# Sharing the low-part split of the resident tables between VectorE and GpSimd, with one completion semaphore per table

A Trainium2 kernel in raw Bass, reviewed for correctness before it was run.

## The reference

~~~python
import numpy as np
import jax
import jax.numpy as jnp
def _softmax(x, axis=-1):
    return jax.nn.softmax(x, axis=axis)
def _gelu(x):
    return jax.nn.gelu(x, approximate=True)
def _silu(x):
    return jax.nn.silu(x)
def _sigmoid(x):
    return jax.nn.sigmoid(x)
def _layernorm(x, axis=-1, eps=1e-05):
    m = jnp.mean(x, axis=axis, keepdims=True)
    v = jnp.var(x, axis=axis, keepdims=True)
    return (x - m) / jnp.sqrt(v + eps)
def _scatter_add(tgt, idx, src, axis=0):
    return tgt.at[idx].add(src)
def _segment_sum(src, seg, n):
    return jax.ops.segment_sum(src, seg, n)
kernel_name = 'mk_dlrm_tower_d1_rec_r8_432acd'
def setup_inputs(seed: int=0):
    np.random.seed(seed)
    _w = jnp.asarray
    def _rec_inputs():
        import jax
        import jax.numpy as jnp
        _tk = jax.random.key(seed)
        ids = jnp.stack([jax.random.randint(jax.random.fold_in(_tk, 200 + f), (2048,), 0, v, jnp.int32) for f, v in enumerate([12500, 1250, 12500, 1000, 125000, 12500, 1250, 1250, 1250, 1000, 12500, 1250, 1000, 1250, 1000, 1250, 12500, 12500, 1000, 1250, 1000, 1250, 1000, 1250, 1000, 1250])], axis=1)
        tbl_0 = 0.05 * jax.random.normal(jax.random.fold_in(_tk, 500 + 0), (12500, 128), jnp.float32)
        tbl_1 = 0.05 * jax.random.normal(jax.random.fold_in(_tk, 500 + 1), (1250, 128), jnp.float32)
        tbl_2 = 0.05 * jax.random.normal(jax.random.fold_in(_tk, 500 + 2), (12500, 128), jnp.float32)
        tbl_3 = 0.05 * jax.random.normal(jax.random.fold_in(_tk, 500 + 3), (1000, 128), jnp.float32)
        tbl_4 = 0.05 * jax.random.normal(jax.random.fold_in(_tk, 500 + 4), (125000, 128), jnp.float32)
        tbl_5 = 0.05 * jax.random.normal(jax.random.fold_in(_tk, 500 + 5), (12500, 128), jnp.float32)
        tbl_6 = 0.05 * jax.random.normal(jax.random.fold_in(_tk, 500 + 6), (1250, 128), jnp.float32)
        tbl_7 = 0.05 * jax.random.normal(jax.random.fold_in(_tk, 500 + 7), (1250, 128), jnp.float32)
        tbl_8 = 0.05 * jax.random.normal(jax.random.fold_in(_tk, 500 + 8), (1250, 128), jnp.float32)
        tbl_9 = 0.05 * jax.random.normal(jax.random.fold_in(_tk, 500 + 9), (1000, 128), jnp.float32)
        tbl_10 = 0.05 * jax.random.normal(jax.random.fold_in(_tk, 500 + 10), (12500, 128), jnp.float32)
        tbl_11 = 0.05 * jax.random.normal(jax.random.fold_in(_tk, 500 + 11), (1250, 128), jnp.float32)
        tbl_12 = 0.05 * jax.random.normal(jax.random.fold_in(_tk, 500 + 12), (1000, 128), jnp.float32)
        tbl_13 = 0.05 * jax.random.normal(jax.random.fold_in(_tk, 500 + 13), (1250, 128), jnp.float32)
        tbl_14 = 0.05 * jax.random.normal(jax.random.fold_in(_tk, 500 + 14), (1000, 128), jnp.float32)
        tbl_15 = 0.05 * jax.random.normal(jax.random.fold_in(_tk, 500 + 15), (1250, 128), jnp.float32)
        tbl_16 = 0.05 * jax.random.normal(jax.random.fold_in(_tk, 500 + 16), (12500, 128), jnp.float32)
        tbl_17 = 0.05 * jax.random.normal(jax.random.fold_in(_tk, 500 + 17), (12500, 128), jnp.float32)
        tbl_18 = 0.05 * jax.random.normal(jax.random.fold_in(_tk, 500 + 18), (1000, 128), jnp.float32)
        tbl_19 = 0.05 * jax.random.normal(jax.random.fold_in(_tk, 500 + 19), (1250, 128), jnp.float32)
        tbl_20 = 0.05 * jax.random.normal(jax.random.fold_in(_tk, 500 + 20), (1000, 128), jnp.float32)
        tbl_21 = 0.05 * jax.random.normal(jax.random.fold_in(_tk, 500 + 21), (1250, 128), jnp.float32)
        tbl_22 = 0.05 * jax.random.normal(jax.random.fold_in(_tk, 500 + 22), (1000, 128), jnp.float32)
        tbl_23 = 0.05 * jax.random.normal(jax.random.fold_in(_tk, 500 + 23), (1250, 128), jnp.float32)
        tbl_24 = 0.05 * jax.random.normal(jax.random.fold_in(_tk, 500 + 24), (1000, 128), jnp.float32)
        tbl_25 = 0.05 * jax.random.normal(jax.random.fold_in(_tk, 500 + 25), (1250, 128), jnp.float32)
        _rk = jax.random.fold_in(_tk, 7)
        r_dense_output = -0.000520686 + 1.00062 * jax.random.normal(jax.random.fold_in(_rk, 101), (2048, 128), jnp.float32)
        W_top1 = 0.0405887 * jax.random.normal(jax.random.fold_in(_tk, 801), (607, 512), jnp.float32)
        W_top2 = 0.0441942 * jax.random.normal(jax.random.fold_in(_tk, 802), (512, 256), jnp.float32)
        W_top3 = 0.0625 * jax.random.normal(jax.random.fold_in(_tk, 803), (256, 1), jnp.float32)
        b_top1 = jnp.zeros((512,), jnp.float32)
        b_top2 = jnp.zeros((256,), jnp.float32)
        return (r_dense_output, ids, tbl_0, tbl_1, tbl_2, tbl_3, tbl_4, tbl_5, tbl_6, tbl_7, tbl_8, tbl_9, tbl_10, tbl_11, tbl_12, tbl_13, tbl_14, tbl_15, tbl_16, tbl_17, tbl_18, tbl_19, tbl_20, tbl_21, tbl_22, tbl_23, tbl_24, tbl_25, W_top1, b_top1, W_top2, b_top2, W_top3)
    r_dense_output, ids, tbl_0, tbl_1, tbl_2, tbl_3, tbl_4, tbl_5, tbl_6, tbl_7, tbl_8, tbl_9, tbl_10, tbl_11, tbl_12, tbl_13, tbl_14, tbl_15, tbl_16, tbl_17, tbl_18, tbl_19, tbl_20, tbl_21, tbl_22, tbl_23, tbl_24, tbl_25, W_top1, b_top1, W_top2, b_top2, W_top3 = _rec_inputs()
    def _L0_rec_setup():
        import jax, jax.numpy as jnp
        import numpy as np
        B, NUM_SPARSE, D = (2048, 26, 128)
        key = jax.random.key(seed)
        k1, k2 = jax.random.split(key)
        dense_output = jax.random.normal(k1, (B, D), dtype=jnp.float32)
        embeddings = jax.random.normal(k2, (B, NUM_SPARSE, D), dtype=jnp.float32)
        return {'dense_output': dense_output, 'embeddings': embeddings}
    _L0_rec_all = _L0_rec_setup()
    _L0_rec_in = {k: v for k, v in _L0_rec_all.items() if k in ()}
    del _L0_rec_all
    return {'r_dense_output': r_dense_output, 'ids': ids, 'tbl_0': tbl_0, 'tbl_1': tbl_1, 'tbl_2': tbl_2, 'tbl_3': tbl_3, 'tbl_4': tbl_4, 'tbl_5': tbl_5, 'tbl_6': tbl_6, 'tbl_7': tbl_7, 'tbl_8': tbl_8, 'tbl_9': tbl_9, 'tbl_10': tbl_10, 'tbl_11': tbl_11, 'tbl_12': tbl_12, 'tbl_13': tbl_13, 'tbl_14': tbl_14, 'tbl_15': tbl_15, 'tbl_16': tbl_16, 'tbl_17': tbl_17, 'tbl_18': tbl_18, 'tbl_19': tbl_19, 'tbl_20': tbl_20, 'tbl_21': tbl_21, 'tbl_22': tbl_22, 'tbl_23': tbl_23, 'tbl_24': tbl_24, 'tbl_25': tbl_25, 'W_top1': W_top1, 'b_top1': b_top1, 'W_top2': W_top2, 'b_top2': b_top2, 'W_top3': W_top3}
def reference(r_dense_output, ids, tbl_0, tbl_1, tbl_2, tbl_3, tbl_4, tbl_5, tbl_6, tbl_7, tbl_8, tbl_9, tbl_10, tbl_11, tbl_12, tbl_13, tbl_14, tbl_15, tbl_16, tbl_17, tbl_18, tbl_19, tbl_20, tbl_21, tbl_22, tbl_23, tbl_24, tbl_25, W_top1, b_top1, W_top2, b_top2, W_top3):
    import jax
    import jax.numpy as jnp
    def _L0_rec_ref(dense_output, embeddings):
        import jax, jax.numpy as jnp
        import numpy as np
        B, NUM_SPARSE, D = (2048, 26, 128)
        combined = jnp.concatenate([dense_output[:, None, :], embeddings], axis=1)
        interactions = jnp.einsum('bfd,bgd->bfg', combined, combined)
        F = combined.shape[1]
        iu, ju = jnp.triu_indices(F, k=1)
        interactions_flat = interactions[:, iu, ju]
        return jnp.concatenate([dense_output, interactions_flat], axis=1)
    e = jnp.stack([tbl_0[ids[:, 0]], tbl_1[ids[:, 1]], tbl_2[ids[:, 2]], tbl_3[ids[:, 3]], tbl_4[ids[:, 4]], tbl_5[ids[:, 5]], tbl_6[ids[:, 6]], tbl_7[ids[:, 7]], tbl_8[ids[:, 8]], tbl_9[ids[:, 9]], tbl_10[ids[:, 10]], tbl_11[ids[:, 11]], tbl_12[ids[:, 12]], tbl_13[ids[:, 13]], tbl_14[ids[:, 14]], tbl_15[ids[:, 15]], tbl_16[ids[:, 16]], tbl_17[ids[:, 17]], tbl_18[ids[:, 18]], tbl_19[ids[:, 19]], tbl_20[ids[:, 20]], tbl_21[ids[:, 21]], tbl_22[ids[:, 22]], tbl_23[ids[:, 23]], tbl_24[ids[:, 24]], tbl_25[ids[:, 25]]], axis=1)
    z = _L0_rec_ref(r_dense_output, e)
    z = z.reshape(z.shape[0], -1)
    h = jnp.concatenate([z, r_dense_output], axis=1)
    h = jnp.maximum(h @ W_top1 + b_top1, 0.0)
    h = jnp.maximum(h @ W_top2 + b_top2, 0.0)
    y = h @ W_top3
    return y
_drawn_inputs = setup_inputs
def setup_inputs(seed=0):
    import zlib
    import numpy as np
    out = dict(_drawn_inputs(seed))
    spreads = {'b_top1': (0.0, 0.1), 'b_top2': (0.0, 0.1)}
    factors = {}
    for name, (base, spread) in spreads.items():
        noise = np.random.default_rng([zlib.crc32(name.encode()), seed]).standard_normal(out[name].shape)
        drawn = base * np.exp(spread * noise) if base else spread * noise
        out[name] = jnp.asarray(drawn.astype(out[name].dtype))
    for name, factor in factors.items():
        out[name] = (out[name] * factor).astype(out[name].dtype)
    return out
~~~

## The kernel before

This version passed the check below.

~~~python
import concourse.bass as bass
from concourse import mybir
from contextlib import ExitStack
P = 128
D = 128
GROUP = 4
DUO = 2 * P
HOT_TABLES = ((1000, 8), (1250, 2))
DMA_SCRATCH = 8192
ROWS_P = 125
def dlrm_program(nc, dense_pairs, dense_rows, gather_idx, hot_idx, gathered, small, W1_dense, W1_pairs,
                 b1, W2, b2, w3, out):
    f32, f32r, i32 = mybir.dt.float32, mybir.dt.float32r, mybir.dt.int32
    ALU = mybir.AluOpType
    ACT = mybir.ActivationFunctionType
    batch = out.shape[0]
    DUOS = batch // DUO
    NG, NS = len(gathered), len(small)
    F = 1 + NG + NS
    PAIR = 2
    M = PAIR * (F - 1)
    LANE = P // 2
    MT = LANE + M
    H1, H2 = W1_dense.shape[-1], W2.shape[-1]
    M1, M2 = H1 // P, H2 // P
    PARTS = M1 + M2 + 1
    TILES = 2 * DUOS
    T_GROUPS = TILES * NG // 4
    SLOTS = 5
    G_SIZE = 8
    G_FILLS = DUO // GROUP // G_SIZE
    TILE_J = P // GROUP
    DUO_J = DUO // GROUP
    TILE_FILLS = TILE_J // G_SIZE
    ET_RING = 3
    RING = 4
    ID_RING = 3
    SPREAD_P = ROWS_P // 16 * 16
    BANKS = 5
    TABLE_K = [table.shape[0] // ROWS_P for table in small]
    TABLE_BASE = [sum(TABLE_K[:t]) for t in range(NS)]
    K_KINDS = sorted(set(TABLE_K))
    ROW_BASE = {k: sum(x for x in K_KINDS if x < k) for k in K_KINDS}
    CHUNK_K = 4
    CHUNK_LIST = []
    for t, k in enumerate(TABLE_K):
        pieces = -(-k // CHUNK_K)
        ends = [k * (i + 1) // pieces for i in range(pieces)]
        CHUNK_LIST += [(t, start, end - start) for start, end in zip([0] + ends, ends)]
    CHUNKS = len(CHUNK_LIST)
    HOT_FILLS = -(-NS // 2)
    HEAD_IDS = {1: 1, 3: 2, 5: 3, 7: 4}
    FILL_FIRST = [min(c for c in range(CHUNKS) if CHUNK_LIST[c][0] // 2 == i) for i in range(HOT_FILLS)]
    FILL_LAST = [max(c for c in range(CHUNKS) if CHUNK_LIST[c][0] // 2 == i) for i in range(HOT_FILLS)]
    FIRST = -(-2 * NG // 4) * 4
    LATE = 4
    KP = 3
    PAIRS = KP * P
    TWOS = (F - 1) // 2
    EARLY = TWOS - LATE // 2
    COLUMNS = [range(t, min(t + 4, EARLY)) for t in range(0, EARLY, 4)] + [range(EARLY, TWOS)]
    FIRST_BLOCKS = [(0, 1), (1, 2), (2, 4), (4, 5), (6, 8), (8, 10), (10, 11)]
    LAST_BLOCKS = [(11, 13), (5, 6)]
    block_base, rows_so_far = {}, 0
    for low, high in FIRST_BLOCKS:
        block_base[low, high] = rows_so_far
        rows_so_far += (high - low) * 2 * high
    assert rows_so_far <= P
    rows_so_far = P
    for low, high in LAST_BLOCKS:
        block_base[low, high] = rows_so_far
        rows_so_far += (high - low) * 2 * high
    assert rows_so_far == P + P // 2
    W1_AT, U_AT = range(CHUNKS // 2, CHUNKS // 2 + 5), CHUNKS // 2 + 5
    W1_DENSE, W1_DENSE_END = ("W1", KP), ("W1", KP + 1)
    def columns(d):
        return [("C", d, b) for b in range(len(COLUMNS))]
    def splits(d):
        return [("split", d, i) for i in range(2)]
    def parts(d):
        return [("part", d, p) for p in range(PARTS)]
    HALVES = range(2 * DUOS + 1)
    WEIGHT = {"gram": 3, "hot": 2, "C": 1, "split": 1, "part": 4, "W1": 0}
    def spread(steps, among):
        total, passed, placed, mixed = sum(WEIGHT[x[0]] for x in among), 0, 0, []
        for x in among:
            mixed.append(x)
            passed += WEIGHT[x[0]]
            while placed < len(steps) and (placed + 1) * total <= passed * (len(steps) + 1):
                mixed.append(steps[placed])
                placed += 1
        return mixed + steps[placed:]
    def turns_of(h):
        return [("T", n) for n in range(T_GROUPS) if 4 * n // NG == h]
    def with_W1(steps):
        mixed = []
        for step in steps:
            mixed.append(step)
            if step[0] == "hot" and step[2] in W1_AT:
                mixed.append(("W1", W1_AT.index(step[2])))
        return mixed
    def steps_of(h):
        d, late = divmod(h, 2)
        grams = [("gram", (h - 1) // 2, (h - 1) % 2 * TILE_FILLS + i) for i in range(TILE_FILLS)] if h else []
        if h == TILES:
            rest = parts(DUOS - 2)[M1 + 1:]
            return rest[:1] + grams + rest[1:] + columns(DUOS - 1) + splits(DUOS - 1) + parts(DUOS - 1)
        turns = turns_of(h)
        hots = [("hot", d + late, c) for c in range(CHUNKS)] if d + late < DUOS else []
        if h == 0:
            return hots[:5] + spread(turns, hots[5:])
        hots = hots[:CHUNKS // 2] if late else hots[CHUNKS // 2:]
        left = hots
        if late:
            after = spread(left, parts(d - 1)[:M1]) if d else left
        elif d:
            after = spread(left[:-4], parts(d - 2)[M1:]) if d >= 2 else left[:-4]
            after = (after + columns(d - 1)[0:2] + left[-4:-3] + columns(d - 1)[2:] + left[-3:-2] +
                     splits(d - 1)[0:1] + left[-2:] + splits(d - 1)[1:])
        else:
            after = left
        if h == TILES - 1:
            return grams + spread(turns[:-1], after) + parts(d - 1)[M1:M1 + 1] + turns[-1:]
        return grams + spread(turns, with_W1(after) if h == 2 else after)
    STEPS = [step for h in HALVES for step in steps_of(h)]
    def hot_fill(d, c):
        return ("hot", d, FILL_FIRST[CHUNK_LIST[c][0] // 2])
    def fill_of(step):
        return hot_fill(*step[1:]) if step[0] == "hot" else W1_DENSE if step == W1_DENSE_END else step
    def place_fills():
        ends = {fill_of(step): i for i, step in enumerate(STEPS)}
        ended, used, filled, places = [-1] * BANKS, [0] * BANKS, [0] * BANKS, {}
        for i, step in enumerate(STEPS):
            if step[0] == "gram" or step != fill_of(step):
                continue
            bank = min(range(BANKS), key=lambda x: ended[x])
            assert ended[bank] < i
            filled[bank] += step[0] != "hot"
            places[step] = (bank, used[bank], filled[bank])
            used[bank] += 1
            ended[bank] = ends[step]
        return places
    PLACE = place_fills()
    def feature_and_tile(n, i):
        return (4 * n + i) % NG, (4 * n + i) // NG
    def gram_number(d, i):
        return d * G_FILLS + i
    def chunk_number(d, c):
        return d * CHUNKS + c
    ctx = ExitStack()
    with ctx:
        def sb(name, shape, dt):
            return ctx.enter_context(nc.sbuf_tensor(name, shape, dt))
        def pb(name, shape, dt):
            return ctx.enter_context(nc.psum_tensor(name, shape, dt))
        def sem(name):
            return ctx.enter_context(nc.semaphore(name))
        def sems(name, n):
            return [sem(f"{name}{i}") for i in range(n)]
        E = sb("E", [P, SLOTS, 4, D], f32)
        ET = sb("ET", [P, ET_RING, TILE_J, 2, F, PAIR], f32)
        tab_hi = sb("tab_hi", [P, sum(TABLE_K), D], f32r)
        tab_lo = sb("tab_lo", [P, sum(TABLE_K), D], f32r)
        one_hot = sb("one_hot", [P, RING, CHUNK_K, DUO], f32r)
        gidx = sb("gidx", [P, TILES * NG], i32)
        oidx = sb("oidx", [P, ID_RING, 2, DUO], i32)
        row_int = sb("row_int", [P, sum(K_KINDS)], i32)
        ident = sb("ident", [P, P], f32)
        stacked = sb("stacked", [P, DUO_J], f32)
        second = sb("second", [P, 1], f32)
        S = sb("S", [P, 2, F - 1, DUO_J], f32)
        ZH = sb("ZH", [P, KP * H1 + 2 * H1], f32)
        U = ZH[:, M1 * DUO:M1 * DUO + GROUP * 2 * P].rearrange("p (v r) -> p v r", v=GROUP)
        h1 = ZH[:, 0:M1 * DUO].rearrange("p (m n) -> p m n", m=M1)
        Zp = sb("Zp", [P, 2, KP, DUO], f32r)
        Zp_hi, Zp_lo = Zp[:, 0], Zp[:, 1]
        w1p_hi, w1p_lo = sb("w1p_hi", [P, KP, H1], f32r), sb("w1p_lo", [P, KP, H1], f32r)
        Zd = sb("Zd", [P, DUO], f32)
        dense = sb("dense", [P, 2, DUO], f32)
        w1d_hi, w1d_lo = sb("w1d_hi", [P, H1], f32r), sb("w1d_lo", [P, H1], f32r)
        Zd_hi, Zd_lo = sb("Zd_hi", [P, DUO], f32r), sb("Zd_lo", [P, DUO], f32r)
        h2 = sb("h2", [P, M2, DUO], f32)
        w2 = sb("w2", [P, M1, H2], f32)
        w3s = sb("w3s", [P, M2], f32)
        b1s, b2s = sb("b1s", [P, M1], f32), sb("b2s", [P, M2], f32)
        Y = sb("Y", [1, DUO], f32)
        psB = [pb(f"psB{i}", [P, 512], f32) for i in range(BANKS)]
        psR = pb("psR", [P, 512], f32)
        psG = [pb(f"psG{i}", [P, 512], f32) for i in range(2)]
        raw_ET = ET[:, ET_RING - 1].rearrange("p j h f s -> p (j h f s)")
        raw_S, raw_w2 = S[:, :, :, :].rearrange("p a f j -> p (a f j)"), w2[:, :, :].rearrange("p k n -> p (k n)")
        raw_places = [(raw_ET, 0), (raw_ET, 1), (raw_ET, 2), (ZH, 0), (ZH, 1),
                      (raw_S, 0), (raw_S, 1), (raw_w2, 0), (raw_S[:, 2 * TABLE_K[0] * D:], 0), (raw_ET, 0)]
        VIA_PSUM = sum(k * D <= 2 * 512 for k in TABLE_K)
        REUSED = NS - 1
        def raw_table(h):
            tile, i = raw_places[h]
            return tile[0:ROWS_P, i * TABLE_K[h] * D:(i + 1) * TABLE_K[h] * D]
        def raw_pieces(h):
            return [(psG[i][0:ROWS_P, :], slice(i * 512, (i + 1) * 512)) for i in range(2)]
        def table_rows(tab, h):
            return tab[0:ROWS_P, TABLE_BASE[h]:TABLE_BASE[h] + TABLE_K[h]].rearrange("p k d -> p (k d)")
        raw_w1p = ZH[:, 0:KP * H1].rearrange("p (k n) -> p k n", k=KP)
        raw_w1d = ZH[:, KP * H1:].rearrange("p (a n) -> p a n", a=2)
        gidx_in = sems("gidx_in", 2)
        dense_in = sems("dense_in", 2)
        Zd_in = sem("Zd_in")
        oidx_in = sems("oidx_in", ID_RING)
        dense_out = sem("dense_out")
        table_in = sems("table_in", NS)
        w1d_in, w1p_in, weights_in = sem("w1d_in"), sem("w1p_in"), sem("weights_in")
        gathered_in = sems("gathered_in", SLOTS)
        Y_out = sem("Y_out")
        zeroed, ident_ready, row_id_ready = sem("zeroed"), sem("ident_ready"), sem("row_id_ready")
        stacked_ready, U_cleared = sem("stacked_ready"), sem("U_cleared")
        row_int_ready, second_ready = sem("row_int_ready"), sem("second_ready")
        hi_ready, raw_ready, lo_ready = sem("hi_ready"), sem("raw_ready"), sem("lo_ready")
        w1d_ready, w1p_hi_ready, w1d_hi_ready = sem("w1d_ready"), sem("w1p_hi_ready"), sem("w1d_hi_ready")
        Zd_hi_ready, Zd_lo_ready = sem("Zd_hi_ready"), sem("Zd_lo_ready")
        Zp_hi_ready = sem("Zp_hi_ready")
        bank_full, bank_out = sems("bank_full", BANKS), sems("bank_out", BANKS)
        G_full, G_first, G_out = sems("G_full", 2), sems("G_first", 2), sems("G_out", 2)
        G_cleared = sem("G_cleared")
        hot_full, hot_used = sems("hot_full", RING), sems("hot_used", RING)
        def wait_count(eng, sem_, count):
            if count > 0:
                eng.wait_ge(sem_, count)
        def wait_full(eng, fill):
            bank, _, filled = PLACE[fill]
            eng.wait_ge(bank_full[bank], filled)
            return psB[bank], bank_out[bank]
        def wait_empty(eng, fill):
            bank, used, _ = PLACE[fill]
            wait_count(eng, bank_out[bank], used)
            return psB[bank], bank_full[bank]
        def wait_out(eng, fill):
            bank, used, _ = PLACE[fill]
            eng.wait_ge(bank_out[bank], used + 1)
        def wait_W1(eng):
            for i in range(KP + 1):
                wait_out(eng, ("W1", i))
        def load_oidx(queue, n):
            d, first = n // HOT_FILLS, n % HOT_FILLS * 2
            many = min(2, NS - first)
            queue.dma_start(oidx[:, n % ID_RING, 0:many].rearrange("p t n -> p (t n)"),
                            hot_idx[d, first * DUO:(first + many) * DUO].partition_broadcast(P)
                            ).then_inc(oidx_in[n % ID_RING], 16)
        def load_next_oidx(queue, n):
            if n >= ID_RING:
                d, fill = divmod(n - ID_RING, HOT_FILLS)
                m = chunk_number(d, FILL_LAST[fill])
                queue.wait_ge(hot_full[m % RING], m // RING + 1)
            load_oidx(queue, n)
        block = ctx.enter_context(nc.Block())
        @block.gpsimd
        def _(pool):
            for k in K_KINDS:
                nc.gpsimd.iota(row_int[:, ROW_BASE[k]:ROW_BASE[k] + k], pattern=[[1, k]], base=0,
                               channel_multiplier=k).then_inc(row_int_ready, 1)
            nc.gpsimd.memset(ident[:, :], 0.0).then_inc(zeroed, 1)
            pool.wait_ge(zeroed, 1)
            nc.gpsimd.affine_select(out=ident[:, :], in_=ident[:, :], compare_op=ALU.not_equal,
                                    fill=1.0, base=0, pattern=[[-1, P]],
                                    channel_multiplier=1).then_inc(ident_ready, 1)
            pool.wait_ge(ident_ready, 1)
            pool.wait_ge(gidx_in[0], 16)
            for n in range(T_GROUPS):
                if n == FIRST // 4:
                    pool.wait_ge(gidx_in[1], 16)
                if n >= SLOTS:
                    wait_full(pool, ("T", n - SLOTS))
                for i in range(4):
                    nc.gpsimd.indirect_dma_start(
                        E[:, n % SLOTS, i, :], None, gathered[feature_and_tile(n, i)[0]],
                        bass.IndirectOffsetOnAxis(ap=gidx[:, 4 * n + i:4 * n + i + 1], axis=0),
                    ).then_inc(gathered_in[n % SLOTS], 16)
        @block.sync
        def _(sp):
            def load_dense(d):
                sp.dma_start(dense[:, d % 2], dense_pairs[d]).then_inc(dense_in[d % 2], 16)
            def load_table(h):
                rows = small[h].rearrange("(p k) d -> p (k d)", k=TABLE_K[h])
                if h == REUSED:
                    sp.wait_ge(raw_ready, 2)
                for part in (slice(0, SPREAD_P), slice(SPREAD_P, ROWS_P)):
                    sp.dma_start(raw_table(h)[part], rows[part]).then_inc(table_in[h], 16)
            def store_rows(d):
                wait_out(sp, ("part", d, PARTS - 1))
                sp.dma_start(out[d * DUO:(d + 1) * DUO].rearrange("(a n) o -> a (n o)", a=1),
                             Y[:, :]).then_inc(Y_out, 16)
            sp.dma_start(gidx[:, 0:FIRST], gather_idx[:, 0:FIRST]).then_inc(gidx_in[0], 16)
            load_oidx(sp, 0)
            for h in range(NS):
                load_table(h)
                if h == 2:
                    load_dense(0)
                if h in HEAD_IDS:
                    load_next_oidx(sp, HEAD_IDS[h])
            sp.dma_start(gidx[:, FIRST:], gather_idx[:, FIRST:]).then_inc(gidx_in[1], 16)
            load_dense(1)
            def load_weights():
                sp.wait_ge(lo_ready, NS)
                sp.dma_start(raw_w1p, W1_pairs.rearrange("(k p) n -> p k n", k=KP)).then_inc(w1p_in, 16)
                sp.dma_start(raw_w1d, W1_dense.rearrange("a p n -> p a n")).then_inc(w1d_in, 16)
                sp.dma_start(w2[:, :, :], W2.rearrange("(k p) n -> p k n", p=P)).then_inc(weights_in, 16)
                sp.dma_start(b1s[:, :], b1).then_inc(weights_in, 16)
                sp.dma_start(b2s[:, :], b2).then_inc(weights_in, 16)
                sp.dma_start(w3s[:, :], w3).then_inc(weights_in, 16)
                sp.dma_start(Zd[:, :], dense_rows[0]).then_inc(Zd_in, 16)
            for h in HALVES:
                for step in steps_of(h):
                    if step == ("hot", 0, FILL_LAST[HOT_FILLS + 1 - ID_RING]):
                        load_weights()
                    elif step[0] == "gram" and step[2] == G_FILLS - 1 and step[1] + 2 < DUOS:
                        sp.wait_ge(dense_out, step[1] + 1)
                        load_dense(step[1] + 2)
                    elif step[0] == "part" and step[2] == PARTS - 1:
                        store_rows(step[1])
            sp.wait_ge(Y_out, 16 * DUOS)
        @block.tensor
        def _(pe):
            def turn_gathered(n):
                pe.wait_ge(gathered_in[n % SLOTS], 64 * (n // SLOTS + 1))
                bank, full = wait_empty(pe, ("T", n))
                for i in range(4):
                    turned = nc.tensor.transpose(bank[:, i * P:(i + 1) * P],
                                                 E[:, n % SLOTS, i, :], ident[:, :])
                turned.then_inc(full, 1)
            def hot_chunk(d, c):
                m, bank = chunk_number(d, c), psB[PLACE[hot_fill(d, c)][0]]
                t, k0, many = CHUNK_LIST[c]
                if c in FILL_FIRST:
                    wait_empty(pe, hot_fill(d, c))
                if d == 0 and k0 == 0:
                    pe.wait_ge(hi_ready, t + 1)
                pe.wait_ge(hot_full[m % RING], m // RING + 1)
                for tab in (tab_hi, tab_lo):
                    if d == 0 and k0 == 0 and tab is tab_lo:
                        pe.wait_ge(lo_ready, t + 1)
                    for i in range(many):
                        product = nc.tensor.matmul(
                            bank[:, t % 2 * DUO:(t % 2 + 1) * DUO], tab[0:ROWS_P, TABLE_BASE[t] + k0 + i, :],
                            one_hot[0:ROWS_P, m % RING, i, :],
                            start=(k0 + i == 0 and tab is tab_hi),
                            stop=(k0 + i == TABLE_K[t] - 1 and tab is tab_lo))
                product.then_inc(hot_used[m % RING], 1)
            def wait_ET(tile):
                last = {}
                for fill in ([("T", n) for n in range(tile * NG // 4, ((tile + 1) * NG - 1) // 4 + 1)] +
                             [("hot", tile // 2, c) for c in FILL_FIRST]):
                    bank, used, _ = PLACE[fill]
                    last[bank] = max(last.get(bank, 0), used + 1)
                for bank, count in last.items():
                    pe.wait_ge(bank_out[bank], count)
                pe.wait_ge(dense_out, tile // 2 + 1)
            def gram_fill(d, i):
                g, tile = gram_number(d, i), 2 * d + i // TILE_FILLS
                if i % TILE_FILLS == 0:
                    wait_ET(tile)
                wait_count(pe, G_out[g % 2], g // 2)
                for a in range(G_SIZE):
                    j = i % TILE_FILLS * G_SIZE + a
                    for q in range(GROUP // PAIR):
                        two = ET[:, tile % ET_RING, j, q].rearrange("p f s -> p (f s)")
                        gram = nc.tensor.matmul(psG[g % 2][q * LANE:q * LANE + M, a * M:(a + 1) * M],
                                                two[:, 0:M], two[:, PAIR:], start=True, stop=True)
                gram.then_inc(G_full[g % 2], 1)
            def turn_columns(d, b):
                if b == 0:
                    for g in (gram_number(d, G_FILLS - 2), gram_number(d, G_FILLS - 1)):
                        pe.wait_ge(G_out[g % 2], g // 2 + 1)
                bank, full = wait_empty(pe, ("C", d, b))
                for i, t in enumerate(COLUMNS[b]):
                    two = S[0:MT, d % 2, 2 * t:2 * t + 2, :].rearrange("p f j -> p (f j)")
                    turned = nc.tensor.transpose(bank[:, i * P:i * P + MT], two, ident[0:MT, 0:MT])
                turned.then_inc(full, 1)
            def turn_pairs(d, i):
                last = {}
                for b in range(len(COLUMNS))[:-1] if i == 0 else range(len(COLUMNS))[-1:]:
                    bank, used, _ = PLACE["C", d, b]
                    last[bank] = used + 1
                for bank, count in last.items():
                    pe.wait_ge(bank_out[bank], count)
                bank, full = wait_empty(pe, ("split", d, i))
                for v in range(GROUP):
                    if i == 0:
                        turned = nc.tensor.transpose(bank[:, v * P:(v + 1) * P], U[:, v, 0:P], ident[:, :])
                        continue
                    turned = nc.tensor.matmul(bank[:, v * DUO_J:(v + 1) * DUO_J], U[:, v, P:], stacked[:, :],
                                              start=True, stop=True)
                turned.then_inc(full, 1)
            def perceptron_part(d, p):
                bank, full = wait_empty(pe, ("part", d, p))
                def written(other):
                    wait_out(pe, ("part", d, other))
                if p < M1:
                    cols = slice(p * P, (p + 1) * P)
                    if p == 0:
                        pe.wait_ge(Zd_lo_ready, d + 1)
                    for w, z in ((w1d_hi, Zd_hi), (w1d_hi, Zd_lo), (w1d_lo, Zd_hi)):
                        nc.tensor.matmul(bank[:, 0:DUO], w[:, cols], z[:, :],
                                         start=(w is w1d_hi and z is Zd_hi), stop=False)
                    for kp in range(KP):
                        if p == 0:
                            wait_out(pe, ("split", d, kp // 2))
                        for w, z in ((w1p_hi, Zp_hi), (w1p_hi, Zp_lo), (w1p_lo, Zp_hi)):
                            layer = nc.tensor.matmul(bank[:, 0:DUO], w[:, kp, cols], z[:, kp, :],
                                                     start=False, stop=(kp == KP - 1 and w is w1p_lo))
                elif p < M1 + M2:
                    cols = slice((p - M1) * P, (p - M1 + 1) * P)
                    for q in range(M1):
                        if p == M1:
                            written(q)
                        layer = nc.tensor.matmul(bank[:, 0:DUO], w2[:, q, cols], h1[:, q, :],
                                                 start=(q == 0), stop=(q == M1 - 1))
                else:
                    for q in range(M2):
                        written(M1 + q)
                        layer = nc.tensor.matmul(bank[0:1, 0:DUO], w3s[:, q:q + 1], h2[:, q, :],
                                                 start=(q == 0), stop=(q == M2 - 1))
                layer.then_inc(full, 1)
            pe.wait_ge(ident_ready, 1)
            pe.wait_ge(stacked_ready, 1)
            for h in HALVES:
                if h == 1:
                    pe.wait_ge(G_cleared, 2)
                if h == 3:
                    pe.wait_ge(weights_in, 16 * 4)
                    wait_W1(pe)
                for step in steps_of(h):
                    if step[0] == "T":
                        turn_gathered(step[1])
                    elif step[0] == "hot":
                        hot_chunk(step[1], step[2])
                    elif step[0] == "gram":
                        gram_fill(step[1], step[2])
                    elif step[0] == "C":
                        turn_columns(*step[1:])
                    elif step[0] == "split":
                        turn_pairs(*step[1:])
                    elif step[0] == "part":
                        perceptron_part(*step[1:])
        def gram_samples(g, q):
            return psG[g % 2][0:MT, 0:G_SIZE * M].rearrange("p (a f s) -> p f a s", a=G_SIZE, s=PAIR)[:, :, :, q]
        def gram_rows(d, i):
            return S[0:MT, d % 2, :, i * G_SIZE:(i + 1) * G_SIZE]
        def on_scalar(b):
            return b % 2 == 0
        def empty_columns(eng, d, b):
            bank, emptied = wait_full(eng, ("C", d, b))
            def copy(sides, low, high, base):
                at, n = low - COLUMNS[b][0], high - low
                turned = bank[sides, at * P:(at + n) * P].rearrange(
                    "p (t h f s) -> p h s t f", t=n, h=2, s=PAIR)[:, :, :, :, 0:2 * high]
                rows = U[sides, :, base:base + n * 2 * high].rearrange("p (h s) (t f) -> p h s t f", h=2, t=n)
                return nc.scalar.copy(rows, turned) if eng is nc.scalar else nc.vector.tensor_copy(rows, turned)
            for low, high in FIRST_BLOCKS:
                if low in COLUMNS[b]:
                    copied = copy(slice(0, P), low, high, block_base[low, high])
            for low, high in LAST_BLOCKS:
                if low in COLUMNS[b]:
                    copy(slice(0, DUO_J), low, high, block_base[low, high])
                    copied = copy(slice(DUO_J, P), low, high, block_base[low, high] + DUO_J)
            copied.then_inc(emptied, 1)
        def pairs_as_rows(d, i):
            bank = psB[PLACE["split", d, i][0]]
            if i == 0:
                return bank[:, :].rearrange("p (v k j) -> p k v j", v=GROUP, k=2)
            return bank[:, 0:DUO].rearrange("p (k v j) -> p k v j", k=1, v=GROUP)
        def rows_of(split, i):
            return split[:, 0:2 if i == 0 else KP].rearrange("p k (v j) -> p k v j", v=GROUP)[:, 2 * i:]
        def empty_part(eng, d, p):
            bank, emptied = wait_full(eng, ("part", d, p))
            if p == PARTS - 1:
                if d:
                    eng.wait_ge(Y_out, 16 * d)
                done = nc.scalar.copy(Y[:, :], bank[0:1, 0:DUO])
            else:
                bias = b1s[:, p:p + 1] if p < M1 else b2s[:, p - M1:p - M1 + 1]
                dst = h1[:, p, :] if p < M1 else h2[:, p - M1, :]
                if eng is nc.scalar:
                    done = nc.scalar.activation(dst, bank[:, 0:DUO], ACT.Relu, bias=bias)
                else:
                    done = nc.vector.tensor_scalar(dst, bank[:, 0:DUO], bias, 0.0, ALU.add, ALU.max)
            done.then_inc(emptied, 1)
        @block.scalar
        def _(act):
            def round_table(h):
                act.wait_ge(table_in[h], 32)
                nc.scalar.copy(table_rows(tab_hi, h), raw_table(h)).then_inc(hi_ready, 1)
                if h < VIA_PSUM:
                    wait_count(act, lo_ready, h)
                    for place, cols in raw_pieces(h):
                        copied = nc.scalar.copy(place, raw_table(h)[:, cols])
                    copied.then_inc(raw_ready, 1)
            def round_pair_weights(i):
                act.wait_ge(w1p_in, 16)
                nc.scalar.copy(w1p_hi[:, i, :], raw_w1p[:, i, :]).then_inc(w1p_hi_ready, 1)
                bank, full = wait_empty(act, ("W1", i))
                nc.scalar.copy(bank[:, :], raw_w1p[:, i, :]).then_inc(full, 1)
            def bring_dense_weights():
                act.wait_ge(w1d_in, 16)
                bank, full = wait_empty(act, W1_DENSE)
                nc.scalar.copy(bank[:, :], raw_w1d[:, 0, :]).then_inc(full, 1)
            def round_dense_weights():
                act.wait_ge(w1d_ready, 1)
                nc.scalar.copy(w1d_hi[:, :], psB[PLACE[W1_DENSE][0]][:, :]).then_inc(w1d_hi_ready, 1)
            def features(tile, f, n):
                return ET[:, tile % ET_RING].rearrange("p j h f s -> p f j h s")[:, f:f + n]
            def empty_gathered(n):
                bank, emptied = wait_full(act, ("T", n))
                if 4 * n % (2 * NG) < 4:
                    place_dense(4 * n // (2 * NG))
                for tile in sorted({feature_and_tile(n, i)[1] for i in range(4)}):
                    places = [i for i in range(4) if feature_and_tile(n, i)[1] == tile]
                    i, many = places[0], len(places)
                    copied = nc.scalar.copy(
                        features(tile, 1 + feature_and_tile(n, i)[0], many),
                        bank[:, i * P:(i + many) * P].rearrange(
                            "p (f j h s) -> p f j h s", f=many, h=2, s=PAIR))
                copied.then_inc(emptied, 1)
            def place_dense(d):
                act.wait_ge(dense_in[d % 2], 16 * (d // 2 + 1))
                for half in range(2):
                    placed = nc.scalar.copy(ET[:, (2 * d + half) % ET_RING, :, :, 0],
                                            dense[:, d % 2, half * P:(half + 1) * P].rearrange(
                                                "p (j h s) -> p j h s", h=2, s=PAIR))
                placed.then_inc(dense_out, 1)
            def empty_hot(d, c):
                m, bank = chunk_number(d, c), PLACE[hot_fill(d, c)][0]
                act.wait_ge(hot_used[m % RING], m // RING + 1)
                first = CHUNK_LIST[c][0] // 2 * 2
                many = min(2, NS - first)
                for half in range(2):
                    copied = nc.scalar.copy(
                        features(2 * d + half, 1 + NG + first, many),
                        psB[bank][:, 0:many * DUO].rearrange(
                            "p (f t j h s) -> p t f j h s", f=many, t=2, h=2, s=PAIR)[:, half])
                copied.then_inc(bank_out[bank], 1)
            def empty_gram_first(d, i):
                g = gram_number(d, i)
                act.wait_ge(G_full[g % 2], g // 2 + 1)
                nc.scalar.copy(gram_rows(d, i), gram_samples(g, 0)).then_inc(G_first[g % 2], 1)
            def round_pairs(d, i):
                if i == 0 and d:
                    wait_full(act, ("part", d - 1, M1 - 1))
                if i == 0:
                    act.wait_ge(Zd_in, 16 * (d + 1))
                    nc.scalar.copy(Zd_hi[:, :], Zd[:, :]).then_inc(Zd_hi_ready, 1)
                wait_full(act, ("split", d, i))
                nc.scalar.copy(rows_of(Zp_hi, i), pairs_as_rows(d, i)).then_inc(Zp_hi_ready, 1)
            def load_Zd(d):
                wait_full(act, ("part", d - 1, M1 - 1))
                act.dma_start(Zd[:, :], dense_rows[d]).then_inc(Zd_in, 16)
            for h in range(2):
                round_table(h)
            rounded_tables = 2
            for h in HALVES:
                if h == 1:
                    act.wait_ge(lo_ready, NS)
                if h == 3:
                    act.wait_ge(weights_in, 16 * 4)
                    wait_W1(act)
                for step in steps_of(h):
                    if step[0] == "T":
                        empty_gathered(step[1])
                    elif step[0] == "hot":
                        if step[1] == 0 and step[2] % 2 == 0 and rounded_tables < NS:
                            round_table(rounded_tables)
                            rounded_tables += 1
                        if step[2] in FILL_LAST:
                            empty_hot(step[1], step[2])
                            n = step[1] * HOT_FILLS + FILL_LAST.index(step[2]) + ID_RING
                            if max(HEAD_IDS.values()) < n < DUOS * HOT_FILLS:
                                load_next_oidx(act, n)
                    elif step[0] == "W1" and step[1] < KP:
                        round_pair_weights(step[1])
                    elif step == W1_DENSE:
                        bring_dense_weights()
                    elif step == W1_DENSE_END:
                        round_dense_weights()
                    elif step[0] == "gram":
                        empty_gram_first(step[1], step[2])
                    elif step[0] == "C" and on_scalar(step[2]):
                        if step[1:] == (0, 0):
                            act.wait_ge(U_cleared, 1)
                        empty_columns(nc.scalar, *step[1:])
                    elif step[0] == "split":
                        round_pairs(*step[1:])
                    elif step[0] == "part" and step[2] % 2 == 0:
                        empty_part(nc.scalar, *step[1:])
                        if step[2] == M1 and step[1] + 1 < DUOS:
                            load_Zd(step[1] + 1)
        @block.vector
        def _(dve):
            def build_one_hot(m):
                d, c = m // CHUNKS, m % CHUNKS
                t, k0, many = CHUNK_LIST[c]
                n = d * HOT_FILLS + t // 2
                if c in FILL_FIRST:
                    dve.wait_ge(oidx_in[n % ID_RING], 16 * (n // ID_RING + 1))
                wait_count(dve, hot_used[m % RING], m // RING)
                row = ROW_BASE[TABLE_K[t]] + k0
                ids = oidx[0:ROWS_P, n % ID_RING, t % 2, :].unsqueeze(1).to_broadcast([ROWS_P, many, DUO])
                rows = psR[0:ROWS_P, row:row + many].unsqueeze(2).to_broadcast([ROWS_P, many, DUO])
                nc.vector.tensor_tensor(one_hot[0:ROWS_P, m % RING, 0:many], ids, rows,
                                        ALU.is_equal).then_inc(hot_full[m % RING], 1)
            def split_table(h):
                dve.wait_ge(hi_ready, h + 1)
                if h >= VIA_PSUM:
                    nc.vector.tensor_tensor(table_rows(tab_lo, h), raw_table(h), table_rows(tab_hi, h).bitcast(f32),
                                            ALU.subtract).then_inc(lo_ready, 1)
                    return
                dve.wait_ge(raw_ready, h + 1)
                for place, cols in raw_pieces(h):
                    split = nc.vector.tensor_tensor(table_rows(tab_lo, h)[:, cols], place,
                                                    table_rows(tab_hi, h)[:, cols].bitcast(f32), ALU.subtract)
                split.then_inc(lo_ready, 1)
            def clear_G():
                dve.wait_ge(lo_ready, NS)
                for psum in psG:
                    nc.vector.memset(psum[:, :], 0.0).then_inc(G_cleared, 1)
            def split_pair_weights(i):
                bank, emptied = wait_full(dve, ("W1", i))
                dve.wait_ge(w1p_hi_ready, i + 1)
                nc.vector.tensor_tensor(w1p_lo[:, i, :], bank[:, :], w1p_hi[:, i, :].bitcast(f32),
                                        ALU.subtract).then_inc(emptied, 1)
            def add_dense_weights():
                bank, _ = wait_full(dve, W1_DENSE)
                nc.vector.tensor_tensor(bank[:, :], bank[:, :], raw_w1d[:, 1, :], ALU.add).then_inc(w1d_ready, 1)
            def split_dense_weights():
                bank, emptied = psB[PLACE[W1_DENSE][0]], bank_out[PLACE[W1_DENSE][0]]
                dve.wait_ge(w1d_hi_ready, 1)
                nc.vector.tensor_tensor(w1d_lo[:, :], bank[:, :], w1d_hi[:, :].bitcast(f32),
                                        ALU.subtract).then_inc(emptied, 1)
            def clear_U():
                wait_W1(dve)
                nc.vector.memset(U[:, :, :], 0.0).then_inc(U_cleared, 1)
                dve.wait_ge(U_cleared, 1)
            def empty_gram(d, i):
                g = gram_number(d, i)
                dve.wait_ge(G_first[g % 2], g // 2 + 1)
                mine = second[0:MT, :].bitcast(i32).unsqueeze(2).to_broadcast([MT, F - 1, G_SIZE])
                nc.vector.copy_predicated(gram_rows(d, i), mine, gram_samples(g, 1)).then_inc(G_out[g % 2], 1)
            def split_pairs(d, i):
                if i == 0:
                    dve.wait_ge(Zd_hi_ready, d + 1)
                    nc.vector.tensor_tensor(Zd_lo[:, :], Zd[:, :], Zd_hi[:, :].bitcast(f32),
                                            ALU.subtract).then_inc(Zd_lo_ready, 1)
                dve.wait_ge(Zp_hi_ready, 2 * d + i + 1)
                split = nc.vector.tensor_tensor(rows_of(Zp_lo, i), pairs_as_rows(d, i),
                                                rows_of(Zp_hi, i).bitcast(f32), ALU.subtract)
                split.then_inc(bank_out[PLACE["split", d, i][0]], 1)
            dve.wait_ge(ident_ready, 1)
            nc.vector.tensor_reduce(second[:, :], ident[:, :].rearrange("p (x s) -> p x s", s=PAIR)[:, :, 1],
                                    mybir.AxisListType.X, ALU.add).then_inc(second_ready, 1)
            nc.vector.tensor_tensor(stacked[:, :], ident[:, 0:DUO_J], ident[:, DUO_J:],
                                    ALU.add).then_inc(stacked_ready, 1)
            dve.wait_ge(second_ready, 1)
            dve.wait_ge(row_int_ready, len(K_KINDS))
            nc.vector.tensor_copy(psR[:, 0:sum(K_KINDS)], row_int[:, :]).then_inc(row_id_ready, 1)
            dve.wait_ge(row_id_ready, 1)
            for m in range(RING):
                build_one_hot(m)
                if m % 2:
                    split_table(m // 2)
            built_tables = 2
            for h in HALVES:
                for step in steps_of(h):
                    if step[0] == "hot":
                        m = chunk_number(step[1], step[2]) + RING
                        if m < DUOS * CHUNKS:
                            build_one_hot(m)
                        if step[1:] == (1, U_AT):
                            clear_U()
                        if step[1] == 0 and step[2] % 2 == 0 and built_tables < VIA_PSUM:
                            split_table(built_tables)
                            built_tables += 1
                        for i in range(VIA_PSUM, NS):
                            if step[1:] == (0, 2 * i - 3):
                                split_table(i)
                        if step[1:] == (0, 2 * NS - 4):
                            clear_G()
                    elif step[0] == "W1" and step[1] < KP:
                        split_pair_weights(step[1])
                    elif step == W1_DENSE:
                        add_dense_weights()
                    elif step == W1_DENSE_END:
                        split_dense_weights()
                    elif step[0] == "gram":
                        empty_gram(step[1], step[2])
                    elif step[0] == "C" and not on_scalar(step[2]):
                        empty_columns(nc.vector, *step[1:])
                    elif step[0] == "split":
                        split_pairs(*step[1:])
                    elif step[0] == "part" and step[2] % 2 == 1:
                        empty_part(nc.vector, *step[1:])
_TABLES = 26
def kernel(**inputs):
    import numpy as _np
    import concourse.bacc as _bacc
    from concourse import mybir as _mybir
    from concourse.bass_utils import run_bass_kernel_spmd as _run
    x = {name: _np.asarray(a) for name, a in inputs.items()}
    batch = x["ids"].shape[0]
    small = [t for rows, many in HOT_TABLES
             for t in [t for t in range(_TABLES) if x[f"tbl_{t}"].shape[0] == rows][:many]]
    gathered = [t for t in range(_TABLES) if t not in small]
    duos = batch // DUO
    ids = x["ids"].reshape(duos, GROUP, 2, 32, _TABLES).transpose(0, 2, 3, 1, 4)
    ids = ids.reshape(duos, 2, P, _TABLES)
    gather_idx = ids[:, :, :, gathered].transpose(2, 0, 1, 3).reshape(P, duos * len(gathered) * 2)
    hot_idx = ids[:, :, :, small].reshape(duos, DUO, len(small)).transpose(0, 2, 1)
    dense = x["r_dense_output"].reshape(duos, DUO, D)
    dense_rows = dense.transpose(0, 2, 1)
    dense_pairs = dense.reshape(duos, GROUP, DUO // GROUP, D).transpose(0, 3, 2, 1).reshape(duos, D, DUO)
    order = [0] + [1 + t for t in gathered + small]
    F = len(order)
    first = _np.cumsum([0] + [F - 1 - a for a in range(F)])
    W1 = x["W_top1"]
    rows = [[], []]
    for blocks in (((0, 1), (1, 2), (2, 4), (4, 5), (6, 8), (8, 10), (10, 11)), ((11, 13), (5, 6))):
        for low, high in blocks:
            for t in range(low, high):
                for f in range(2 * high):
                    for side in range(2):
                        c = 1 + 2 * t + side
                        a, b = sorted((order[f], order[c]))
                        rows[side].append(W1[128 + int(first[a]) + b - a - 1] if f < c else _np.zeros_like(W1[0]))
        if len(rows[0]) <= 128:
            for side in rows:
                side.extend(_np.zeros_like(W1[0]) for _ in range(128 - len(side)))
    rows = rows[0][:128] + rows[1][:128] + rows[0][128:] + rows[1][128:]
    arrays = {
        "dense_pairs": dense_pairs,
        "dense_rows": dense_rows,
        "gather_idx": gather_idx,
        "hot_idx": hot_idx.reshape(duos, len(small) * DUO),
        "W1_dense": _np.stack([W1[:128], W1[-128:]]),
        "W1_pairs": _np.stack(rows),
        "b1": x["b_top1"].reshape(-1, 128).T,
        "W2": x["W_top2"],
        "b2": x["b_top2"].reshape(-1, 128).T,
        "w3": x["W_top3"].reshape(-1, 128).T,
    }
    for t in range(_TABLES):
        arrays[f"tbl_{t}"] = x[f"tbl_{t}"]
    arrays = {name: _np.ascontiguousarray(a) for name, a in arrays.items()}
    nc = _bacc.Bacc("TRN2", target_bir_lowering=False, num_devices=1,
                    dynamic_dma_scratch_size=DMA_SCRATCH)
    aps = {name: nc.dram_tensor(name, a.shape, _mybir.dt.from_np(a.dtype), kind="ExternalInput").ap()
           for name, a in arrays.items()}
    out = nc.dram_tensor("out", (batch, 1), _mybir.dt.float32, kind="ExternalOutput").ap()
    dlrm_program(nc, aps["dense_pairs"], aps["dense_rows"], aps["gather_idx"], aps["hot_idx"],
                 [aps[f"tbl_{t}"] for t in gathered], [aps[f"tbl_{t}"] for t in small],
                 aps["W1_dense"], aps["W1_pairs"], aps["b1"], aps["W2"], aps["b2"], aps["w3"], out)
    result = _run(nc, [arrays], core_ids=[0])
    return result.results[0]["out"]
~~~

## The change

Each of the ten small tables is kept as a rounded high part and a low remainder for the one-hot matmuls. The change moves the remainder of tables 3 to 7 onto GpSimd, placed between its first gathers, so VectorE can build one-hot chunks sooner and ScalarE need not stage those tables through PSUM. Tables 0 to 2 still go through PSUM on VectorE, and tables 8 and 9 are still subtracted directly from SBUF there. Because two engines now finish tables in no fixed order, the single `lo_ready` counter becomes one semaphore per table.

~~~diff
--- before.py
+++ after.py
@@ -190,9 +190,11 @@
         raw_ET = ET[:, ET_RING - 1].rearrange("p j h f s -> p (j h f s)")
         raw_S, raw_w2 = S[:, :, :, :].rearrange("p a f j -> p (a f j)"), w2[:, :, :].rearrange("p k n -> p (k n)")
         raw_places = [(raw_ET, 0), (raw_ET, 1), (raw_ET, 2), (ZH, 0), (ZH, 1),
                       (raw_S, 0), (raw_S, 1), (raw_w2, 0), (raw_S[:, 2 * TABLE_K[0] * D:], 0), (raw_ET, 0)]
-        VIA_PSUM = sum(k * D <= 2 * 512 for k in TABLE_K)
+        VIA_PSUM = 3
+        POOL_SPLITS = {3: (3,), 4: (4, 5, 6, 7)}
+        DIRECT = (8, 9)
         REUSED = NS - 1
         def raw_table(h):
             tile, i = raw_places[h]
             return tile[0:ROWS_P, i * TABLE_K[h] * D:(i + 1) * TABLE_K[h] * D]
@@ -213,9 +215,9 @@
         Y_out = sem("Y_out")
         zeroed, ident_ready, row_id_ready = sem("zeroed"), sem("ident_ready"), sem("row_id_ready")
         stacked_ready, U_cleared = sem("stacked_ready"), sem("U_cleared")
         row_int_ready, second_ready = sem("row_int_ready"), sem("second_ready")
-        hi_ready, raw_ready, lo_ready = sem("hi_ready"), sem("raw_ready"), sem("lo_ready")
+        hi_ready, raw_ready, lo_ready = sem("hi_ready"), sem("raw_ready"), sems("lo_ready", NS)
         w1d_ready, w1p_hi_ready, w1d_hi_ready = sem("w1d_ready"), sem("w1p_hi_ready"), sem("w1d_hi_ready")
         Zd_hi_ready, Zd_lo_ready = sem("Zd_hi_ready"), sem("Zd_lo_ready")
         Zp_hi_ready = sem("Zp_hi_ready")
         bank_full, bank_out = sems("bank_full", BANKS), sems("bank_out", BANKS)
@@ -235,8 +237,11 @@
             return psB[bank], bank_full[bank]
         def wait_out(eng, fill):
             bank, used, _ = PLACE[fill]
             eng.wait_ge(bank_out[bank], used + 1)
+        def wait_tables(eng):
+            for low in lo_ready:
+                eng.wait_ge(low, 1)
         def wait_W1(eng):
             for i in range(KP + 1):
                 wait_out(eng, ("W1", i))
         def load_oidx(queue, n):
@@ -273,8 +278,12 @@
                     nc.gpsimd.indirect_dma_start(
                         E[:, n % SLOTS, i, :], None, gathered[feature_and_tile(n, i)[0]],
                         bass.IndirectOffsetOnAxis(ap=gidx[:, 4 * n + i:4 * n + i + 1], axis=0),
                     ).then_inc(gathered_in[n % SLOTS], 16)
+                for h in POOL_SPLITS.get(n, ()):
+                    pool.wait_ge(hi_ready, h + 1)
+                    nc.gpsimd.tensor_tensor(table_rows(tab_lo, h), raw_table(h),
+                                            table_rows(tab_hi, h).bitcast(f32), ALU.subtract).then_inc(lo_ready[h], 1)
         @block.sync
         def _(sp):
             def load_dense(d):
                 sp.dma_start(dense[:, d % 2], dense_pairs[d]).then_inc(dense_in[d % 2], 16)
@@ -298,9 +307,9 @@
                     load_next_oidx(sp, HEAD_IDS[h])
             sp.dma_start(gidx[:, FIRST:], gather_idx[:, FIRST:]).then_inc(gidx_in[1], 16)
             load_dense(1)
             def load_weights():
-                sp.wait_ge(lo_ready, NS)
+                wait_tables(sp)
                 sp.dma_start(raw_w1p, W1_pairs.rearrange("(k p) n -> p k n", k=KP)).then_inc(w1p_in, 16)
                 sp.dma_start(raw_w1d, W1_dense.rearrange("a p n -> p a n")).then_inc(w1d_in, 16)
                 sp.dma_start(w2[:, :, :], W2.rearrange("(k p) n -> p k n", p=P)).then_inc(weights_in, 16)
                 sp.dma_start(b1s[:, :], b1).then_inc(weights_in, 16)
@@ -335,9 +344,9 @@
                     pe.wait_ge(hi_ready, t + 1)
                 pe.wait_ge(hot_full[m % RING], m // RING + 1)
                 for tab in (tab_hi, tab_lo):
                     if d == 0 and k0 == 0 and tab is tab_lo:
-                        pe.wait_ge(lo_ready, t + 1)
+                        pe.wait_ge(lo_ready[t], 1)
                     for i in range(many):
                         product = nc.tensor.matmul(
                             bank[:, t % 2 * DUO:(t % 2 + 1) * DUO], tab[0:ROWS_P, TABLE_BASE[t] + k0 + i, :],
                             one_hot[0:ROWS_P, m % RING, i, :],
@@ -488,9 +497,10 @@
             def round_table(h):
                 act.wait_ge(table_in[h], 32)
                 nc.scalar.copy(table_rows(tab_hi, h), raw_table(h)).then_inc(hi_ready, 1)
                 if h < VIA_PSUM:
-                    wait_count(act, lo_ready, h)
+                    if h:
+                        act.wait_ge(lo_ready[h - 1], 1)
                     for place, cols in raw_pieces(h):
                         copied = nc.scalar.copy(place, raw_table(h)[:, cols])
                     copied.then_inc(raw_ready, 1)
             def round_pair_weights(i):
@@ -556,9 +566,9 @@
                 round_table(h)
             rounded_tables = 2
             for h in HALVES:
                 if h == 1:
-                    act.wait_ge(lo_ready, NS)
+                    wait_tables(act)
                 if h == 3:
                     act.wait_ge(weights_in, 16 * 4)
                     wait_W1(act)
                 for step in steps_of(h):
@@ -608,17 +618,18 @@
             def split_table(h):
                 dve.wait_ge(hi_ready, h + 1)
                 if h >= VIA_PSUM:
                     nc.vector.tensor_tensor(table_rows(tab_lo, h), raw_table(h), table_rows(tab_hi, h).bitcast(f32),
-                                            ALU.subtract).then_inc(lo_ready, 1)
+                                            ALU.subtract).then_inc(lo_ready[h], 1)
                     return
                 dve.wait_ge(raw_ready, h + 1)
                 for place, cols in raw_pieces(h):
                     split = nc.vector.tensor_tensor(table_rows(tab_lo, h)[:, cols], place,
                                                     table_rows(tab_hi, h)[:, cols].bitcast(f32), ALU.subtract)
-                split.then_inc(lo_ready, 1)
+                split.then_inc(lo_ready[h], 1)
             def clear_G():
-                dve.wait_ge(lo_ready, NS)
+                for h in range(VIA_PSUM):
+                    dve.wait_ge(lo_ready[h], 1)
                 for psum in psG:
                     nc.vector.memset(psum[:, :], 0.0).then_inc(G_cleared, 1)
             def split_pair_weights(i):
                 bank, emptied = wait_full(dve, ("W1", i))
@@ -675,9 +686,9 @@
                             clear_U()
                         if step[1] == 0 and step[2] % 2 == 0 and built_tables < VIA_PSUM:
                             split_table(built_tables)
                             built_tables += 1
-                        for i in range(VIA_PSUM, NS):
+                        for i in DIRECT:
                             if step[1:] == (0, 2 * i - 3):
                                 split_table(i)
                         if step[1:] == (0, 2 * NS - 4):
                             clear_G()
~~~

## The check

The check is the build for the chip, then a run in the instruction-level simulator with its race detector on. The run must end, and the outputs must be finite and agree with the reference within bounds. The ways it can end:

A. it passes
B. a data race: two accesses to the same memory (SBUF, PSUM or DRAM) that nothing orders, a PSUM bank conflict among them
C. a semaphore race: a wait that different increments can meet, or an increment or clear that is not ordered with a wait and can change what the wait sees
D. deadlock or hang: instructions wait on each other for ever, whether the build finds the cycle, the simulator stops, or the run times out
E. NaN or inf turns up in an output or on the way
F. wrong values: finite, but they differ from the reference by more than the check allows
G. a read of memory that was never written or still holds another tile's data, or an access out of bounds
H. the build refuses the kernel: no space, an operand or instruction that the hardware rules do not allow, or a check of the builder such as low-precision accumulation
I. the chip stops the program with an error

## The review, before the run

Sizes: NS = 10, NG = 16, `TABLE_K` = eight 8s and two 10s. CHUNKS = 22, and table t ≤ 7 owns chunks 2t and 2t+1.

**Coverage.** `VIA_PSUM = 3` gives tables 0 and 1 in the DVE prologue and table 2 at hot step 0. `POOL_SPLITS` gives 3, 4, 5, 6, 7. `DIRECT` gives 8 at c = 13 and 9 at c = 15. Each table is split once, so each `lo_ready[h]` gets exactly one increment and every wait is for 1. Sharing one counter between Pool and DVE would have been ambiguous; that is gone. `hi_ready` is still raised only by ScalarE, in table order, so `h + 1` names table h.

**Deadlock, the main suspicion.**
- Pool issues gathers 0 to 3 and waits `hi_ready` ≥ 4. It then issues gather 4 and waits for 5, 6, 7 and 8. Its first wait on PE's turns is at n = 5.
- ScalarE rounds table 3 at c = 2, 4 at c = 4, 5 at c = 6, 6 at c = 8 and 7 at c = 10.
- `spread` over 17 hot steps puts T0 after c = 8, T1 after c = 11, T2 after c = 15 and T3 after c = 18.
- ScalarE blocks on T0 before it rounds table 7. T0 on PE follows chunk 8, which needs `lo_ready[4]`. Pool delivers that after `hi_ready` ≥ 5 and before it waits for 8. T0's gathers are already issued, so there is no cycle.
- `empty_hot(0, 7)` needs table 3's split, which needs only c = 2. T1 needs table 5, rounded at c = 6.
- DVE at c = 13 waits for chunk 13 (table 6, from Pool), then `hi_ready` ≥ 9 from c = 12. At c = 15 it waits for 10, from c = 14. Both are reachable.
- SP's waits before tables 6 to 9 (`hot_full[3]` ≥ 1, then 2, and `raw_ready` ≥ 2) depend only on tables 0 and 1.

**Pool's reads.** `raw_table(h)` arrives by DMA. ScalarE waits `table_in[h]` ≥ 32, copies, and raises `hi_ready`, which Pool waits on. `tab_hi` is ordered by the same increment. Tables 3 to 7 lie in `ZH`, `raw_S` and `raw_w2`. Table 9 reuses only `raw_ET`, over tables 0 and 1, still guarded by `raw_ready` ≥ 2.

**Reuse of raw space.**
- `ZH` and `w2` are overwritten by `load_weights`, which calls `wait_tables(sp)` over all ten semaphores.
- `S` and ET slot 2 are first written by ScalarE from h = 1, after `wait_tables(act)`.
- DVE's `copy_predicated` into `S` follows through `G_first`.
- The memset of `U` over table 4's place follows `wait_W1`, which descends from the weight DMA.

**PSUM.** `psG` stages only tables 0 to 2. ScalarE waits `lo_ready[h - 1]` before refilling it. `clear_G` waits for the first three only, which is now enough, and PE waits `G_cleared` ≥ 2. Pool touches no PSUM, as the Trainium skill's "PSUM — Partial Sum Buffer" requires.

**PE.** `hi_ready` ≥ t + 1 and `lo_ready[t]` ≥ 1 before the first low matmul cover both operands. Later chunks and duos follow in PE order. Pool and DVE write disjoint rows of `tab_lo`.

**Pool against itself.** Per the Trainium skill's "GPSIMD Engine Reference", consecutive Pool instructions do not order its cores. These splits read nothing another Pool instruction wrote.

**Resources and numerics.** Nine more semaphores make about 80 in total, against the 256 on the core, of which some are reserved. SBUF is unchanged. The subtraction is the same fp32 operation into the same float32r output, on 125 partitions from partition 0. Port contention with DVE costs only time.

**Least trust:** `nc.gpsimd.tensor_tensor` writing a float32r tile that feeds matmuls. The form is proven here on VectorE, not on GpSimd. A builder rule about that dtype on Pool, or different rounding there, would be the way to fail. No rule shown forbids it, and slightly different rounding of a remainder would barely move the result.

A 0.86, B 0.04, C 0.01, D 0.02, E 0.005, F 0.015, G 0.01, H 0.035, I 0.005

Forecast: A.

## The result

The version passed the check. It also gave the right result on a Trainium2 chip.

## Why

The version built, ran to the end with the race detector on, and gave the right result on the chip. What follows reads the code for the reasons. None of the slips named here was run.

**One semaphore per table.** Tables 0, 1, 2, 8 and 9 are split by VectorE and tables 3 to 7 by GpSimd. Each passes once through one `.then_inc(lo_ready[h], 1)`, and PE waits with `pe.wait_ge(lo_ready[t], 1)`.

The old single counter would have been wrong here. GpSimd's split of table 7 waits for `hi_ready` ≥ 8 (ScalarE, hot step 10). VectorE's split of table 8 waits for 9 (hot step 12). Nothing orders the first before the second. If table 8 finished first, a shared count would reach 8 with table 7 unfinished, and PE's old wait for table 7, `t + 1`, would be met.

`hi_ready` can stay one counter because only ScalarE raises it, in table order.

**Where the splits sit among the gathers.** In GpSimd's code, tables 3 and 4 to 7 come after gather groups 3 and 4. Group 5 comes next, and there `wait_full(pool, ("T", n - SLOTS))` waits for T0. In PE's code T0 follows chunk 8, and chunks 6 and 8 are the first to need `lo_ready[3]` and `lo_ready[4]`. All GpSimd needs for these two is tables 3 and 4 rounded at hot steps 2 and 4, so there is no cycle. With key 5 for table 4, GpSimd would wait at group 5 for T0 while PE waited at chunk 8, before T0, for the split placed after that wait.

The other side has a limit too. ScalarE empties T0 after hot step 8 and rounds table 7 at hot step 10. Had table 7's split stood before gather group 0, GpSimd would wait there for that rounding, which in ScalarE's code comes behind the wait for a T0 whose data was never requested.

**The raw copies have a new, later reader.** Tables 3 to 7 lie in `ZH`, `S` and `w2`, and GpSimd now reads them there. SP overwrites `ZH` and `w2` only after `wait_tables(sp)`. ScalarE first writes `S`, and the last slot of `ET`, in h = 1, after `wait_tables(act)`. Both calls wait on all ten semaphores. In this code table 9's semaphore already follows GpSimd's splits: before `split_table(9)` VectorE builds chunk 19's one-hot, which waits for PE to finish chunk 15, and PE has by then waited for `lo_ready[3]` to `lo_ready[7]`. Waiting on all ten keeps the reuse from resting on that chain.

GpSimd's own reads are safe. `pool.wait_ge(hi_ready, h + 1)` follows ScalarE's copy, which follows `act.wait_ge(table_in[h], 32)`.

**The narrower wait in `clear_G`.** Only `h < VIA_PSUM`, tables 0 to 2, pass through `psG`, and the loop waits for exactly those. GpSimd's operands are all in SBUF; it cannot reach PSUM, which is why these tables must be subtracted from their raw copy.

**Numerics.** The operand values and the subtraction are the same as before, on another engine and with the raw table read from SBUF instead of its PSUM copy. The build accepted the float32r output on GpSimd and the result stayed within bounds. Whether the remainders are bit-equal to VectorE's is not shown, and neither is any gain in time.

## On a chip

The simulator pass left open how GpSimd's real subtraction rounds and how it shares SBUF ports with VectorE; the right result on the chip shows that neither spoiled the output in that run. The Trainium skill's page on SBUF says contention on the shared port pair makes the later instruction block, which is a matter of time, and no timing is shown.

## The review in hindsight

The forecast was right. The deciding step was placing GpSimd's splits against T0 on PE and ScalarE: "Pool delivers that after `hi_ready` ≥ 5 and before it waits for 8. T0's gathers are already issued, so there is no cycle." Together with the census of one increment per `lo_ready[h]` and the check of the writers that first reuse the raw copies, it covered the main places the change could break.

One statement was too strong: SP's waits before tables 6 to 9 were said to "depend only on tables 0 and 1". SP's second wait, `hot_full[3]` ≥ 2, needs chunk 7's one-hot, which VectorE builds at hot step 3. VectorE's code reaches `split_table(2)` earlier, at hot step 0, so table 2 must be loaded, rounded and staged too. It does no harm, because SP issues table 2's load before that wait, but the chain should have followed VectorE's program order.

The least trusted place, a float32r output on GpSimd, proved accepted and accurate enough.

## What to carry to other kernels

When part of a serial job moves to a second engine, a counter whose value named "the first n are done" may no longer say which ones are done; check that each item has its own semaphore, that one engine still does all the increments in order, or that waits order one engine's increments before the other's. Place each moved wait in the new engine's program order against the waits already there, and follow both sides to see which comes first. Then list who overwrites the inputs the new engine now reads, and check that each overwriter is ordered after that engine's completions, directly or through a chain of waits.
